# A change to a kernel

A Trainium2 kernel in Tile for eight cores. Each change is traced through the code before it is run; then its result is given, and at the end why.

## The inputs

From the reference program:

~~~python
kernel_name = 'mk_adaln_ffn_d1_seqx_r4_e3c43f'
~~~

The reference program's inputs, by name, type and shape, before any split over the cores:

~~~text
x: bfloat16 [16, 256, 512]
cond_2048: bfloat16 [16, 512]
L0_cond_W_emb: bfloat16 [512, 1024]
L0_cond_b_emb: bfloat16 [1024]
L0_cond_g_norm: bfloat16 [512]
L0_cond_W_qkv: bfloat16 [512, 1536]
L0_cond_g_q: bfloat16 [32]
L0_cond_g_k: bfloat16 [32]
L0_cond_W_out: bfloat16 [512, 512]
L0_ffn_w_fc: bfloat16 [2048, 512]
L0_ffn_w_proj: bfloat16 [512, 2048]
~~~

## The kernel

This version passes the check below.

~~~python
import ml_dtypes
import numpy as np
from concourse import mybir
import concourse.bass as bass
from concourse.libnrt import ArmIdentity
from concourse.kernels.custom_comms.operand import get_peer_info
BF = mybir.dt.bfloat16
F32 = mybir.dt.float32
ALU = mybir.AluOpType
ACT = mybir.ActivationFunctionType
AX = mybir.AxisListType
ALL8 = ("core_a", "core_b", "hbm")
GROUPS = [list(range(8))]
EPS = 1e-6
LOGIT_SAFE = 64.0
CLIP = (128.0 - 1e-6) / 128.0
def input_shard_spec():
    return {
        "x": (ALL8, None, None),
        "cond_2048": (ALL8, None),
        "L0_ffn_w_fc": (ALL8, None),
        "L0_ffn_w_proj": (None, ALL8),
    }
def kernel(tc, ins, outs):
    nc = tc.nc
    x_d, cond_d = ins["x"], ins["cond_2048"]
    wemb_d, bemb_d, gn_d = ins["L0_cond_W_emb"], ins["L0_cond_b_emb"], ins["L0_cond_g_norm"]
    wqkv_d, gq_d, gk_d, wout_d = ins["L0_cond_W_qkv"], ins["L0_cond_g_q"], ins["L0_cond_g_k"], ins["L0_cond_W_out"]
    wfc_d, wproj_d = ins["L0_ffn_w_fc"], ins["L0_ffn_w_proj"]
    out_d = outs[0]
    const_np = np.zeros((128, 288), np.float32)
    const_np[:, 0:128] = np.eye(128)
    for p in range(128):
        const_np[p, 128 + p // 32] = 1.0 / 32
        for u in range(4):
            const_np[32 * u + p // 32, 160 + p] = 1.0
    const_d = nc.inline_tensor(const_np.astype(ml_dtypes.bfloat16), name="consts")
    def follow(later, earlier):
        tc.add_manual_dep(later.ins, earlier.ins.name, mybir.DependencyInfo(mybir.DependencyClass.NoSync, mybir.DependencyReason.DATA), reason="issue order")
    with tc.sbuf_pool(name="sb", bufs=1) as sb, tc.sbuf_pool(name="wk", bufs=2) as wk, tc.sbuf_pool(name="w1", bufs=1) as w1, tc.psum_pool(name="ps", bufs=2) as ps:
        with tc.manual_schedule(engines={mybir.EngineType.PE}):
            nc.scalar.preload_act_table_set("natural_log_exp_and_others")
            small = sb.tile([20, 128], BF, name="small")
            gsm = sb.tile([2, 128], BF, name="gsm")
            consts = sb.tile([128, 288], BF, name="consts_sb")
            xt = sb.tile([128, 4, 512], BF, name="xt")
            wemb = sb.tile([128, 4, 1024], BF, name="wemb", tag="early")
            wqkv = sb.tile([128, 4, 1536], BF, name="wqkv")
            wfp = sb.tile([128, 2, 1024], BF, name="wfp")
            wout = sb.tile([128, 4, 512], BF, name="wout")
            wemb_v = wemb_d[:, :].rearrange("(c p) n -> p c n", p=128)
            wqkv_v = wqkv_d[:, :].rearrange("(c p) n -> p c n", p=128)
            x_v = x_d[:, :, :].rearrange("b (t p) d -> p b t d", p=128)
            nc.scalar.dma_start(out=small[0:8, :], in_=cond_d[:, :].rearrange("b (c p) -> (b c) p", p=128))
            nc.scalar.dma_start(out=small[8:16, :], in_=bemb_d[:].rearrange("(c p) -> c p", p=128))
            nc.scalar.dma_start(out=small[16:20, :], in_=gn_d[:].rearrange("(c p) -> c p", p=128))
            nc.sync.dma_start(out=xt[:, 0:2, :], in_=x_v[:, 0])
            nc.sync.dma_start(out=consts[:, 0:128], in_=const_d[:, 0:128])
            nc.sync.dma_start(out=xt[:, 2:4, :], in_=x_v[:, 1])
            nc.sync.dma_start(out=wemb[:, 0:2, :], in_=wemb_v[:, 0:2, :])
            nc.sync.dma_start(out=wemb[:, 2:4, :], in_=wemb_v[:, 2:4, :])
            nc.sync.dma_start(out=gsm[0:1, :].rearrange("o (r d) -> o r d", r=4), in_=gq_d[:].unsqueeze(0).unsqueeze(0).broadcast_to((1, 4, 32)))
            nc.sync.dma_start(out=gsm[1:2, :].rearrange("o (r d) -> o r d", r=4), in_=gk_d[:].unsqueeze(0).unsqueeze(0).broadcast_to((1, 4, 32)))
            nc.sync.dma_start(out=wqkv[:, :, 0:256], in_=wqkv_v[:, :, 0:256])
            nc.sync.dma_start(out=wqkv[:, :, 512:768], in_=wqkv_v[:, :, 512:768])
            nc.sync.dma_start(out=consts[:, 128:288], in_=const_d[:, 128:288])
            nc.sync.dma_start(out=wfp[:, 0, :].rearrange("p (a b) -> p a b", a=2), in_=wfc_d[:, :].rearrange("(a p) d -> p a d", p=128))
            nc.sync.dma_start(out=wfp[:, 1, :].rearrange("p (a b) -> p a b", a=4), in_=wproj_d[:, :].rearrange("(a p) d -> p a d", p=128))
            for col, n in ((1024, 512), (256, 256), (768, 256)):
                nc.sync.dma_start(out=wqkv[:, :, col:col + n], in_=wqkv_v[:, :, col:col + n])
            nc.sync.dma_start(out=wout[:], in_=wout_d[:, :].rearrange("(c p) n -> p c n", p=128))
            ident = consts[:, 0:128]
            blk = consts[:, 128:160]
            sel = consts[:, 160:288]
            ones = sb.tile([128, 512], BF, name="ones")
            nc.vector.memset(ones[:], 1.0)
            onesf = sb.tile([128, 128], F32, name="onesf")
            nc.vector.memset(onesf[:], 1.0)
            epst = sb.tile([128, 1], F32, name="epst")
            nc.vector.memset(epst[:], EPS)
            halfn = sb.tile([128, 4], F32, name="halfn")
            nc.gpsimd.memset(halfn[:], -0.5)
            p_warm = ps.tile([128, 1024], F32, name="p_warm", tag="big")
            def warm(n, src):
                for _ in range(n):
                    nc.tensor.matmul(p_warm[:, 0:256], ones[:, 0:128], src[:, 0:256], start=True, stop=True)
            ssq = sb.tile([128, 4], F32, name="ssq")
            rx = sb.tile([128, 4], F32, name="rx")
            xs = sb.tile([128, 4, 512], BF, name="xs")
            for b in range(2):
                for t in (2 * b, 2 * b + 1):
                    junk = w1.tile([128, 512], BF, name="junk", tag="junk")
                    nc.scalar.activation(junk[:], xt[:, t, :], ACT.Square, accum_out=ssq[:, t:t + 1])
                bs = slice(2 * b, 2 * b + 2)
                nc.scalar.activation(rx[:, bs], ssq[:, bs], ACT.Ln, bias=epst[:], scale=1.0 / 512)
                nc.scalar.activation(rx[:, bs], rx[:, bs], ACT.Exp, scale=-0.5)
                for t in (2 * b, 2 * b + 1):
                    nc.vector.tensor_scalar(xs[:, t, :], xt[:, t, :], rx[:, t:t + 1], None, ALU.mult)
            warm(24, ones)
            p_small = ps.tile([128, 20], BF, name="p_small", tag="sm")
            nc.tensor.transpose(p_small[:], small[0:20, :], ident[0:20, 0:20])
            smT = sb.tile([128, 20], F32, name="smT")
            nc.vector.tensor_copy(smT[:], p_small[:])
            condT = sb.tile([128, 8], BF, name="condT")
            nc.vector.tensor_copy(condT[:], p_small[:, 0:8])
            xm = sb.tile([128, 4, 512], BF, name="xm")
            p_xs = []
            for b in range(2):
                p_x = ps.tile([128, 4, 256], BF, name="p_x", tag="mid")
                for c in range(4):
                    for t in range(2):
                        nc.tensor.transpose(p_x[:, c, t * 128:(t + 1) * 128], xs[:, 2 * b + t, c * 128:(c + 1) * 128], ident)
                p_xs.append(p_x)
            p_ss = ps.tile([128, 8, 2], F32, name="p_ss", tag="sm")
            for j in range(8):
                for c in range(4):
                    nc.tensor.matmul(p_ss[:, j, :], wemb[:, c, j * 128:(j + 1) * 128], condT[:].rearrange("p (b c) -> p c b", b=2)[:, c, :], start=(c == 0), stop=(c == 3))
            ss = sb.tile([128, 8, 2], F32, name="ss")
            nc.vector.tensor_tensor(ss[:], p_ss[:], smT[:, 8:16].unsqueeze(2).broadcast_to((128, 8, 2)), ALU.add)
            aa = sb.tile([128, 4, 2], F32, name="aa")
            nc.vector.scalar_tensor_tensor(aa[:], ss[:, 0:4, :], 1.0, smT[:, 16:20].unsqueeze(2).broadcast_to((128, 4, 2)), ALU.add, ALU.mult)
            warm(14, xs[:, 3, :])
            for b in range(2):
                bt = slice(b * 256, (b + 1) * 256)
                for c in range(4):
                    if c % 2 == 0 or (b, c) == (1, 3):
                        last_v = nc.vector.tensor_scalar(xm[:, c, bt], p_xs[b][:, c, :], aa[:, c, b:b + 1], ss[:, 4 + c, b:b + 1], ALU.mult, ALU.add)
                    else:
                        last_a = nc.scalar.activation(xm[:, c, bt], p_xs[b][:, c, :], ACT.Identity, scale=aa[:, c, b:b + 1], bias=ss[:, 4 + c, b:b + 1])
            p_g = ps.tile([128, 2], BF, name="p_g", tag="sm")
            nc.tensor.transpose(p_g[:], gsm[:], ident[0:2, 0:2])
            gT = sb.tile([128, 2], F32, name="gT")
            nc.vector.tensor_copy(gT[:], p_g[:])
            gqk = sb.tile([128, 1], F32, name="gqk")
            nc.vector.tensor_tensor(gqk[:], gT[:, 0:1], gT[:, 1:2], ALU.mult)
            gqkb = sb.tile([128, 1], BF, name="gqkb")
            nc.vector.tensor_copy(gqkb[:], gqk[:])
            p_gr = ps.tile([1, 128], F32, name="p_gr", tag="sm")
            nc.tensor.matmul(p_gr[:], gqkb[:], ident, start=True, stop=True)
            gmax = sb.tile([1, 1], F32, name="gmax")
            nc.vector.tensor_reduce(gmax[:], p_gr[:], AX.X, ALU.max, apply_absolute_value=True)
            flag = sb.tile([1, 1], mybir.dt.int32, name="flag")
            nc.vector.tensor_scalar(flag[:], gmax[:], LOGIT_SAFE / 32.0 ** 0.5, None, ALU.is_gt)
            unsafe = nc.values_load(flag[0:1, 0:1], min_val=0, max_val=1)
            asum = sb.tile([128, 2], F32, name="asum")
            allsum = sb.tile([1, 8, 2], F32, name="allsum")
            gam = sb.tile([128, 2], F32, name="gam")
            thr = sb.tile([128, 2], F32, name="thr")
            nthr = sb.tile([128, 2], F32, name="nthr")
            wT = sb.tile([128, 2, 1024], BF, name="wT")
            wall = sb.tile([128, 8, 2048], BF, name="wall")
            def w_sum():
                junkw = w1.tile([128, 1024], BF, name="junkw", tag="junk")
                follow(nc.vector.tensor_reduce(asum[:, 0:1], wfp[:, 0, :], AX.X, ALU.add, apply_absolute_value=True), last_v)
                follow(nc.scalar.activation(junkw[:], wfp[:, 1, :], ACT.Abs, accum_out=asum[:, 1:2]), last_a)
                p_as = ps.tile([128, 2], F32, name="p_as", tag="sm")
                nc.tensor.matmul(p_as[:], onesf[:], asum[:], start=True, stop=True)
                mysum = sb.tile([1, 2], F32, name="mysum")
                nc.vector.tensor_copy(mysum[:], p_as[0:1, :])
                with tc.collective(replica_groups=GROUPS, shared_outs=[allsum[:]], sems=1) as cc:
                    (recv,) = cc.sems
                    inc = cc.remote_dma_broadcast_einops(allsum[:], mysum[:], remote_sem=recv, repeat="R p f -> S p R f")
                    cc.wait_inc(recv, inc, acquire=[allsum[:]])
            def w_thr():
                p_gm = ps.tile([128, 8, 2], F32, name="p_gm", tag="sm")
                nc.tensor.matmul(p_gm[:].rearrange("p a b -> p (a b)"), onesf[0:1, :], allsum[:].rearrange("p a b -> p (a b)"), start=True, stop=True)
                gsum = sb.tile([128, 2], F32, name="gsum")
                nc.vector.tensor_reduce(gsum[:], p_gm[:].rearrange("p a b -> p b a"), AX.X, ALU.add)
                nc.vector.tensor_scalar(gam[:], gsum[:], 1.0 / (2048 * 512), None, ALU.mult)
                nc.vector.tensor_scalar(thr[:], gam[:], EPS, 0.5, ALU.add, ALU.mult)
                nc.vector.tensor_scalar(nthr[:], thr[:], -1.0, None, ALU.mult)
            def w_ternary(i):
                eng = nc.vector
                neg = wk.tile([128, 1024], BF, name="neg", tag="hc")
                eng.tensor_scalar(neg[:], wfp[:, i, :], nthr[:, i:i + 1], None, ALU.is_lt)
                pos = wk.tile([128, 1024], BF, name="pos", tag="hh")
                eng.tensor_scalar(pos[:], wfp[:, i, :], thr[:, i:i + 1], None, ALU.is_gt)
                return pos, neg
            def w_sub(pn):
                wtn = wk.tile([128, 1024], BF, name="wtn", tag="hT")
                nc.vector.tensor_tensor(wtn[:], pn[0][:], pn[1][:], ALU.subtract)
                return wtn
            def w_trans(i, wtn):
                p_w = ps.tile([128, 1024], BF, name="p_w", tag="mid")
                if i == 0:
                    for c in range(4):
                        for a in range(2):
                            nc.tensor.transpose(p_w[:, c * 256 + a * 128:c * 256 + (a + 1) * 128], wtn[:, a * 512 + c * 128:a * 512 + (c + 1) * 128], ident)
                    nc.vector.tensor_copy(wT[:, i, :], p_w[:])
                else:
                    for c in range(2):
                        for a in range(4):
                            nc.tensor.transpose(p_w[:, c * 512 + a * 128:c * 512 + (a + 1) * 128], wtn[:, a * 256 + c * 128:a * 256 + (c + 1) * 128], ident)
                    nc.vector.tensor_copy(wT[:, i, :], p_w[:])
            def w_send():
                with tc.collective(replica_groups=GROUPS, shared_outs=[wall[:]], sems=1) as cc:
                    (recv,) = cc.sems
                    inc = cc.remote_dma_broadcast_einops(wall[:], wT[:].rearrange("p a b -> p (a b)"), remote_sem=recv, repeat="R p f -> S p R f")
                    cc.wait_inc(recv, inc, acquire=[wall[:]])
            qT = sb.tile([128, 4, 512], BF, name="qT")
            kT = sb.tile([128, 4, 512], BF, name="kT")
            vt = sb.tile([128, 4, 512], BF, name="vt")
            oT = sb.tile([128, 4, 512], BF, name="oT")
            def emit_v(t, act=False):
                p_v = ps.tile([128, 512], F32, name="p_v", tag="mid")
                for c in range(4):
                    nc.tensor.matmul(p_v[:], xm[:, c, t * 128:(t + 1) * 128], wqkv[:, c, 1024:1536], start=(c == 0), stop=(c == 3))
                if act:
                    nc.scalar.copy(vt[:, t, :], p_v[:])
                else:
                    nc.vector.tensor_copy(vt[:, t, :], p_v[:])
            raws, rss = {}, {}
            pqs = {}
            def qk_a(g, parts=(0, 1)):
                if 0 in parts:
                    raws[g] = sb.tile([128, 2, 512], BF, name=f"raw{g}"), wk.tile([128, 2, 512], BF, name="sq")
                    pqs[g] = ps.tile([128, 2, 512], F32, name="p_q", tag="big")
                for i in parts:
                    col = i * 512 + g * 128
                    for c in range(4):
                        nc.tensor.matmul(pqs[g][:, i, :], wqkv[:, c, col:col + 128], xm[:, c, :], start=(c == 0), stop=(c == 3))
            def qk_r(g):
                rw, sq = raws[g]
                if g != 3:
                    nc.scalar.copy(rw[:], pqs[g][:])
                else:
                    nc.vector.tensor_copy(rw[:], pqs[g][:])
                nc.vector.tensor_tensor(sq[:], rw[:], rw[:], ALU.mult)
            def qk_m(gs):
                n = 64 * len(gs)
                p_ms = ps.tile([128, 512], F32, name="p_ms", tag="sm")
                for u in range(2 * len(gs)):
                    nc.tensor.matmul(p_ms[32 * u:32 * u + 32, :], blk, raws[gs[u // 2]][1][:, u % 2, :], start=True, stop=True, tile_position=(0, 32 * u))
                lnm = wk.tile([128, 512], F32, name="lnm", tag="h")
                nc.scalar.activation(lnm[0:n, :], p_ms[0:n, :], ACT.Ln, bias=epst[0:n, :])
                rs = wk.tile([128, 512], BF, name="rs")
                nc.scalar.activation(rs[0:n, :], lnm[0:n, :], ACT.Exp, scale=-0.5)
                for k, g in enumerate(gs):
                    rss[g] = rs, 2 * k
            def qk_b(g):
                rs, u0 = rss[g]
                pbs = [ps.tile([128, 512], F32, name="p_b", tag="mid") for i in range(2)]
                for i in range(2):
                    r = slice(32 * (u0 + i), 32 * (u0 + i) + 32)
                    nc.tensor.matmul(pbs[i][:], sel[r, :], rs[r, :], start=True, stop=True, tile_position=(32 * (u0 + i), 0))
                nc.vector.tensor_tensor(qT[:, g, :], raws[g][0][:, 0, :], pbs[0][:], ALU.mult)
                nc.vector.scalar_tensor_tensor(kT[:, g, :], raws[g][0][:, 1, :], gqk[:], pbs[1][:], ALU.mult, ALU.mult)
            live = {}
            def L(b, g, hps=(0, 1)):
                for hp in hps:
                    p_l = ps.tile([128, 2, 2, 256], F32, name="p_l", tag="big")
                    for kt in range(2):
                        k0 = b * 256 + kt * 128
                        for j2 in range(2):
                            j = hp * 2 + j2
                            r = slice(32 * j, 32 * j + 32)
                            nc.tensor.matmul(p_l[:, j2, kt, :], kT[r, g, k0:k0 + 128], qT[r, g, b * 256:(b + 1) * 256], start=True, stop=True, tile_position=(32 * j, 0))
                    pt = wk.tile([128, 2, 2, 256], BF, name=f"pt{hp}")
                    exp_ops.append(nc.scalar.activation(pt[:], p_l[:], ACT.Exp, scale=32.0 ** -0.5))
                    live.setdefault((b, g), []).append(pt)
            exp_ops = []
            def P(b, g, fill=0):
                pts = live.pop((b, g))
                p_o = ps.tile([128, 2, 256], F32, name="p_o", tag="sm")
                for _ in range(fill):
                    nc.tensor.matmul(p_o[:].rearrange("p a b -> p (a b)"), ident, ones[:], start=True, stop=True)
                for z in range(2):
                    for kt in range(2):
                        for j in range(4):
                            r = slice(32 * j, 32 * j + 32)
                            h = 4 * g + j
                            w = vt[:, 2 * b + kt, h * 32:(h + 1) * 32] if z == 0 else ones[:, 0:32]
                            nc.tensor.matmul(p_o[r, z, :], w, pts[j // 2][:, j % 2, kt, :], start=(kt == 0), stop=(kt == 1), tile_position=(0, 32 * j))
                rec = wk.tile([128, 256], F32, name="rec")
                if (b, g) in ((0, 2),):
                    nc.vector.reciprocal(rec[:], p_o[:, 1, :])
                else:
                    lns = wk.tile([128, 256], F32, name="lns")
                    nc.scalar.activation(lns[:], p_o[:, 1, :], ACT.Ln)
                    exp_ops.append(nc.scalar.activation(rec[:], lns[:], ACT.Exp, scale=-1.0))
                nc.vector.tensor_tensor(oT[:, g, b * 256:(b + 1) * 256], rec[:], p_o[:, 0, :], ALU.mult)
            def attend_with_max():
                for b in range(2):
                    for g in range(4):
                        for qt in range(2):
                            q0 = b * 256 + qt * 128
                            p_l = ps.tile([128, 4, 256], F32, name="p_lm", tag="big")
                            for j in range(4):
                                r = slice(32 * j, 32 * j + 32)
                                nc.tensor.matmul(p_l[:, j, :], qT[r, g, q0:q0 + 128], kT[r, g, b * 256:(b + 1) * 256], start=True, stop=True, tile_position=(32 * j, 0))
                            mx = wk.tile([128, 3, 4], F32, name="mx")
                            nc.vector.tensor_reduce(mx[:, 0, :], p_l[:], AX.X, ALU.max)
                            nc.vector.tensor_scalar(mx[:, 0, :], mx[:, 0, :], -(32.0 ** -0.5), None, ALU.mult)
                            pe = wk.tile([128, 4, 256], BF, name="pe", tag="pt0")
                            for j in range(4):
                                nc.scalar.activation(pe[:, j, :], p_l[:, j, :], ACT.Exp, scale=32.0 ** -0.5, bias=mx[:, 0, j:j + 1], accum_out=mx[:, 1, j:j + 1])
                            nc.vector.reciprocal(mx[:, 2, :], mx[:, 1, :])
                            p_t = ps.tile([128, 8, 128], BF, name="p_tm", tag="mid")
                            for u in range(8):
                                nc.tensor.transpose(p_t[:, u, :], pe[:, u // 2, (u % 2) * 128:(u % 2 + 1) * 128], ident)
                            peT = wk.tile([128, 8, 128], BF, name="peT", tag="pt1")
                            nc.scalar.copy(peT[:], p_t[:])
                            p_o = ps.tile([128, 4, 32], F32, name="p_om", tag="sm")
                            for u in range(8):
                                h = 4 * g + u // 2
                                nc.tensor.matmul(p_o[:, u // 2, :], peT[:, u, :], vt[:, 2 * b + u % 2, h * 32:(h + 1) * 32], start=(u % 2 == 0), stop=(u % 2 == 1))
                            om = wk.tile([128, 4, 32], BF, name="om")
                            nc.vector.tensor_tensor(om[:], p_o[:], mx[:, 2, :].unsqueeze(2).broadcast_to((128, 4, 32)), ALU.mult)
                            p_ot = ps.tile([128, 128], BF, name="p_ot", tag="mid")
                            nc.tensor.transpose(p_ot[:], om[:].rearrange("p a b -> p (a b)"), ident)
                            nc.vector.tensor_copy(oT[:, g, q0:q0 + 128], p_ot[:])
            xhT = sb.tile([128, 4, 512], BF, name="xhT")
            mv1 = sb.tile([128, 4, 2], F32, name="mv1")
            r1 = sb.tile([128, 4], F32, name="r1")
            s1 = sb.tile([128, 4], F32, name="s1")
            xhs = {}
            def rstd(out, var, scale, gamma):
                nc.gpsimd.tensor_scalar(out, var, scale, EPS, ALU.mult, ALU.add)
                nc.gpsimd.tensor_tensor(out, out, halfn[:, 0:1], ALU.pow)
                nc.gpsimd.tensor_tensor(out, out, gamma, ALU.mult)
            def absmax(ga):
                nc.vector.tensor_scalar(ga[:, 0:1], ga[:, 2:3], CLIP, ga[:, 3:4], ALU.mult, ALU.max)
                nc.vector.tensor_scalar(ga[:, 1:2], ga[:, 0:1], -1.0, None, ALU.mult)
            def emit_y(t):
                p_y = ps.tile([128, 512], F32, name="p_y", tag="mid")
                for c in range(4):
                    nc.tensor.matmul(p_y[:], oT[:, c, t * 128:(t + 1) * 128], wout[:, c, :], start=(c == 0), stop=False)
                for c in range(4):
                    nc.tensor.matmul(p_y[:, c * 128:(c + 1) * 128], oT[:, c, t * 128:(t + 1) * 128], ident, start=False, stop=(c == 3))
                st = wk.tile([128, 6], F32, name="st")
                nc.vector.bn_stats(st[:], p_y[:])
                nc.vector.bn_aggr(mv1[:, t, :], st[:])
                rstd(s1[:, t:t + 1], mv1[:, t, 1:2], 1.0, gam[:, 0:1])
                xc = wk.tile([128, 512], BF, name="xc")
                ga = wk.tile([128, 4], F32, name="ga")
                nc.vector.tensor_scalar(xc[:], p_y[:], mv1[:, t, 0:1], -1e30, ALU.subtract, ALU.max, accum_out=ga[:, 2:3])
                junkm = w1.tile([128, 512], BF, name="junkm", tag="junkm")
                nc.vector.tensor_scalar(junkm[:], xc[:], -CLIP, -1e30, ALU.mult, ALU.max, accum_out=ga[:, 3:4])
                absmax(ga)
                xh = wk.tile([128, 512], BF, name="xh")
                nc.vector.tensor_scalar(xh[:], xc[:], ga[:, 0:1], ga[:, 1:2], ALU.min, ALU.max)
                xhs[t] = xh
            def y_trans(t):
                p_t = ps.tile([128, 4, 128], BF, name="p_t", tag="mid")
                for c in range(4):
                    nc.tensor.transpose(p_t[:, c, :], xhs[t][:, c * 128:(c + 1) * 128], ident)
                nc.scalar.copy(xhT[:, :, t * 128:(t + 1) * 128], p_t[:])
            wfcv = wall[:, :, 0:1024].rearrange("p r (c o) -> p r c o", c=4)
            wprv = wall[:, :, 1024:2048].rearrange("p r (c o) -> p r c o", c=2)
            pieces = [(0, 0, 512), (1, 0, 512), (2, 0, 512), (3, 0, 256), (3, 256, 512)]
            gat = [sb.tile([128, 8, c1 - c0], BF, name=f"gat{k}", tag=("gat0", "gat1", "gat2", "early", "gat4")[k]) for k, (_, c0, c1) in enumerate(pieces)]
            res = sb.tile([128, 4, 512], BF, name="res")
            out_v = out_d[:, :, :].rearrange("(r b) (t p) d -> p b t r d", b=2, p=128)
            hst, hhs, hTs, pfs = {}, {}, {}, {}
            def fc(t, half):
                if half == 0:
                    hst[t] = wk.tile([128, 2, 1024], BF, name="h"), wk.tile([128, 2], F32, name="hs")
                h, hs = hst[t]
                p_h = ps.tile([128, 2, 512], F32, name="p_h", tag="big")
                for q in range(2):
                    r = (half * 2 + q) * 2
                    for c in range(4):
                        nc.tensor.matmul(p_h[:, q, :].rearrange("p (a b) -> p a b", a=2), xhT[:, c, t * 128:(t + 1) * 128], wfcv[:, r:r + 2, c, :], start=(c == 0), stop=(c == 3))
                gl = nc.scalar.activation(h[:, half, :], p_h[:].rearrange("p a b -> p (a b)"), ACT.Gelu, scale=s1[:, t:t + 1], accum_out=hs[:, half:half + 1])
                for e in exp_ops[-2:]:
                    follow(gl, e)
                if half == 0:
                    return
                m2 = wk.tile([128, 1], F32, name="m2")
                nc.vector.tensor_scalar(m2[:], hs[:, 0:1], hs[:, 1:2], 1.0 / 2048, ALU.add, ALU.mult)
                hc = wk.tile([128, 2048], BF, name="hc")
                ga = wk.tile([128, 4], F32, name="ga2")
                nc.vector.tensor_scalar(hc[:], h[:].rearrange("p a b -> p (a b)"), m2[:], -1e30, ALU.subtract, ALU.max, accum_out=ga[:, 2:3])
                junkm = w1.tile([128, 2048], BF, name="junkm2", tag="junkm")
                nc.vector.tensor_scalar(junkm[:], hc[:], -CLIP, -1e30, ALU.mult, ALU.max, accum_out=ga[:, 3:4])
                absmax(ga)
                hh = wk.tile([128, 2048], BF, name="hh")
                nc.vector.tensor_scalar(hh[:], hc[:], ga[:, 0:1], ga[:, 1:2], ALU.min, ALU.max)
                hhs[t] = hh, hc
            s2 = sb.tile([128, 4], F32, name="s2")
            def var(t):
                vs = wk.tile([128, 1], F32, name="vs")
                junk2 = w1.tile([128, 2048], BF, name="junk2", tag="junk")
                nc.scalar.activation(junk2[:], hhs[t][1][:], ACT.Square, accum_out=vs[:])
                rstd(s2[:, t:t + 1], vs[:], 1.0 / 2048, gam[:, 1:2])
            def T(t):
                hh = hhs[t][0]
                hTs[t] = hT = wk.tile([128, 16, 128], BF, name="hT")
                for q in range(2):
                    p_t = ps.tile([128, 8, 128], BF, name="p_t2", tag="mid")
                    for c in range(8):
                        nc.tensor.transpose(p_t[:, c, :], hh[:, (q * 8 + c) * 128:(q * 8 + c + 1) * 128], ident)
                    nc.scalar.copy(hT[:, q * 8:(q + 1) * 8, :], p_t[:])
            def proj(t, half):
                if half == 0:
                    pfs[t] = ps.tile([128, 512], F32, name="p_f", tag="sm")
                for c in range(8 * half, 8 * half + 8):
                    nc.tensor.matmul(pfs[t][:], hTs[t][:, c, :], wprv[:, c // 2, c % 2, :], start=(c == 0), stop=(c == 15))
                if half == 1:
                    finish(t, t, 0, 512)
            def proj_cols(t, k, c0, c1):
                pf = ps.tile([128, 512], F32, name="p_f", tag="sm")
                for c in range(16):
                    nc.tensor.matmul(pf[:, 0:c1 - c0], hTs[t][:, c, :], wprv[:, c // 2, c % 2, c0:c1], start=(c == 0), stop=(c == 15))
                pfs[t] = pf
                finish(t, k, c0, c1)
            def finish(t, k, c0, c1):
                nc.vector.scalar_tensor_tensor(res[:, t, c0:c1], pfs[t][:, 0:c1 - c0], s2[:, t:t + 1], xt[:, t, c0:c1], ALU.mult, ALU.add)
                cc = box[0]
                recv = cc.sems[k]
                for arm in tc.SwitchCoreId([mybir.EngineType.Pool, mybir.EngineType.SP], n=128):
                    rank = arm.logical % 8
                    base = arm.logical - rank
                    if rank == 0:
                        total = 0
                        for r in range(1, 8):
                            pr = get_peer_info(_pa_of(base + r), arm.pa)
                            total += bin(pr.peer_dma_mask).count("1")
                        cc.wait_entry_barrier(synchronizes=[gat[k][:]])
                        nc.sync.dma_start(out=out_v[:, t // 2, t % 2, 0, c0:c1], in_=res[:, t, c0:c1])
                        cc.wait_inc(recv, total, acquire=[gat[k][:, 1:8, :]])
                        nc.sync.dma_start(out=out_v[:, t // 2, t % 2, 1:8, c0:c1], in_=gat[k][:, 1:8, :])
                    else:
                        peer = get_peer_info(arm.pa, _pa_of(base))
                        cc.remote_dma(gat[k][:, rank, :], res[:, t, c0:c1], remote_sem=recv, pid=peer.peer_pid, routing_id=peer.peer_routing_id, dma_engine_mask=peer.peer_dma_mask)
            box = []
            qk_a(0)
            qk_r(0)
            w_sum()
            qk_a(1)
            qk_r(1)
            qk_m([0])
            qk_a(2)
            qk_b(0)
            qk_m([1])
            with tc.manual_schedule(engines={mybir.EngineType.Activation, mybir.EngineType.DVE}):
                qk_r(2)
                qk_a(3, (0,))
                L(0, 0, (0,))
                w_thr()
                qk_m([2])
                pn = w_ternary(0)
                qk_a(3, (1,))
                qk_r(3)
                wt0 = w_sub(pn)
                L(0, 0, (1,))
                emit_v(0, True)
                L(1, 0, (0,))
                emit_v(1)
                L(1, 0, (1,))
                qk_b(1)
                wt1 = w_sub(w_ternary(1))
                P(0, 0)
                qk_m([3])
                emit_v(2, True)
                L(0, 1, (0,))
                w_trans(0, wt0)
                emit_v(3, True)
                L(0, 1, (1,))
                w_trans(1, wt1)
                w_send()
                qk_b(2)
                P(1, 0)
                L(0, 2, (0,))
                qk_b(3)
                L(0, 2, (1,))
                P(0, 1, 1)
                L(0, 3)
                P(0, 2, 2)
                L(1, 1)
                P(0, 3, 2)
                L(1, 2)
                emit_y(0)
                P(1, 1, 2)
                L(1, 3)
                emit_y(1)
                P(1, 2, 2)
                P(1, 3, 2)
                y_trans(0)
                y_trans(1)
                with tc.If(unsafe == 1):
                    attend_with_max()
                    emit_y(0)
                    y_trans(0)
                    emit_y(1)
                    y_trans(1)
                nc.scalar.preload_act_table_set("gelu_and_others")
                fc(0, 0)
                emit_y(2)
                emit_y(3)
                fc(0, 1)
                fc(1, 0)
                y_trans(2)
                fc(1, 1)
                y_trans(3)
                with tc.collective(replica_groups=GROUPS, shared_outs=[g[:] for g in gat], sems=5) as cc:
                    box.append(cc)
                    fc(2, 0)
                    T(0)
                    var(0)
                    fc(2, 1)
                    T(1)
                    proj(0, 0)
                    proj(0, 1)
                    var(1)
                    fc(3, 0)
                    fc(3, 1)
                    T(2)
                    proj(1, 0)
                    proj(1, 1)
                    proj(2, 0)
                    var(2)
                    T(3)
                    proj(2, 1)
                    var(3)
                    proj_cols(3, 3, 0, 256)
                    proj_cols(3, 4, 256, 512)
_PA = {}
def _pa_of(logical):
    if not _PA:
        for k in range(128):
            a = ArmIdentity(k, n=128)
            _PA[a.logical] = a.pa
    return _PA[logical]
~~~

## The check

Each version is built for the chip and then run in the instruction-level simulator with its race detector on. The run must end, and the outputs must be finite and agree with the reference within bounds. A version can fail by a data race, a semaphore race, a deadlock, NaN or inf, wrong values, a read of memory that it has not written, or a refusal by the build. The simulator fills memory that was never written with NaN and refuses most reads of bytes that still belong to an earlier tile. Tile gives a tile its slot at its first write; tiles of one tag take their slots in the order in which the code first writes them, while other ready work may be reordered; a deadlock over slots is found when the kernel is built.

## Change 1, to the kernel above

~~~diff
--- before.py
+++ after.py
@@ -12,7 +12,7 @@
 ALL8 = ("core_a", "core_b", "hbm")
 GROUPS = [list(range(8))]
 EPS = 1e-6
-LOGIT_SAFE = 64.0
+LOGIT_SAFE = 1.0
 CLIP = (128.0 - 1e-6) / 128.0
 def input_shard_spec():
     return {
~~~

### Trace

1. The diff has one hunk. `LOGIT_SAFE` goes from 64.0 to 1.0. It touches no buffer, tag, shape or semaphore directly; it is the immediate in `nc.vector.tensor_scalar(flag[:], gmax[:], LOGIT_SAFE / 32.0 ** 0.5, None, ALU.is_gt)`, which feeds `unsafe` and `tc.If(unsafe == 1)`.

2. Threshold. Before: 64 / 5.657 = 11.31. After: 1 / 5.657 = 0.177. `gmax` is the largest |g_q·g_k| over 128 lanes (32 values repeated four times). The drawn gains are not printed. For norm gains near one the product is near one: below 11.31, above 0.177. The flag therefore turns from 0 to 1, and the body of the `If` runs for the first time. Every core computes the flag from `gq_d` and `gk_d`, which are not in the shard spec, so all eight cores agree.

3. Can the newly run body deadlock over slots or fail to build? It was traced and scheduled with the old constant too; only an immediate differs. `pe` has tag `pt0` with 4·256·2 = 2048 bytes, equal to `pt0`'s 2·2·256·2; `peT` has 8·128·2 = 2048 in `pt1`. PSUM: `p_lm` 4096 bytes in `big`, `p_tm` 2048 in `mid`, `p_om` 512 in `sm`. These fit the existing slots, so nothing grows.

4. Are the values right? First trip b=0, g=0, qt=0: `p_l[q, j, k]` is q·k for head j over 256 keys. `mx[:, 0]` becomes -max/5.657 and is the bias of `Exp`; `mx[:, 1]` receives the row sums, `mx[:, 2]` their reciprocals. `p_t` block u = 2j + kt is transposed from `pe[:, j, kt*128:...]`, and the second matmul pairs it with `vt[:, 2*b + u % 2, ...]`. That matches head 4g + u//2. `om` is scaled by the reciprocals, transposed to (j d) × q and stored in `oT[:, g, 0:128]`. The last trip b=1, g=3, qt=1 writes columns 384:512. The algebra equals the softmax of the fast path.

5. Does the `p_o` accumulation lose bits? For u=0 start, u=1 finishes; u=2 starts a new group in the same bank at columns 32:64. The earlier group is already complete, so clearing its bits costs nothing. Closed.

6. Are the repeated `emit_y(0)` and `emit_y(1)` sound? They rewrite `mv1`, `s1` and `xhs[0]`, `xhs[1]`; `y_trans` rewrites `xhT[:, :, 0:256]` ahead of `fc(0, 0)`. `gam` was set in `w_thr`. `emit_y(2)` and `emit_y(3)` read the new `oT` afterwards. The gelu table preload follows the `If`, and each `Exp` precedes it. Closed.

7. Do the score matmuls collide in PSUM? The line is `nc.tensor.matmul(p_l[:, j, :], qT[r, g, q0:q0 + 128], kT[r, g, ...], ..., tile_position=(32 * j, 0))` into `ps.tile([128, 4, 256], F32)`. Each j covers 256·4 = 1024 bytes. j=0 occupies bytes 0–1023 and j=1 bytes 1024–2047: both in the first 2 KiB bank, all 128 partitions. j=2 and j=3 share the second bank. Row tiles are 0, 32, 64, 96, all distinct.

8. Compare `L`: `p_l[:, j2, kt, :]` gives each j2 512 floats, a full bank, so j2=0 and j2=1 write different banks. `qk_b` likewise gives each row tile its own `p_b`. `qk_m` and `P` share banks only across column tiles. Only the fallback puts two row tiles in one bank.

9. Does anything order j=0 before j=1? Both are TensorE, consecutive, with no wait between them. The Trainium skill's PSUM page says different row tiles may not access one bank at the same time, that software must synchronise them, and that such writes raise a collision at four or more fp32 columns; here there are 256. The skill's TensorE page says matmuls in different row groups start about 4 ns apart and run concurrently. Queue order therefore does not separate the writes. It recurs on all 16 trips, twice each.

10. Weighing. The flag very likely flips, the arithmetic of the branch closes, and the slots close. The remaining fault is the pair of row tiles in one bank, met at the first trip of `attend_with_max`. Whether the detector models concurrency inside TensorE is not shown in the code, so a pass stays possible; the forecast is a PSUM bank conflict.

Verdict before the run: it fails with a data race (chance of passing: 42 in 100).

### Result

The version failed with a data race.

~~~text
concourse.bass_interp.WorkerRaceCondition: Worker process crashed during simulation: 1 (exit code 1), 2 (exit code 1), 3 (exit code 1), 4 (exit code 1), 5 (exit code 1), 6 (exit code 1), 7 (exit code 1), 8 (exit code 1)
Worker 1 raised bass_rust.PsumBankConflict: PSUM bank conflict (core 0): PE WRITE(p_lm_865) and the earlier PE WRITE(p_lm_865) both use PSUM bank 0, partitions 0-31, and nothing orders them: the earlier instruction is PE instruction #796 and engine PE is only synchronized with PE instructions through #706. PSUM collision: two Tensor Engine matmuls from different row tiles (stationary operands at SBUF partitions 0 and 32, tiling mode 32x128) write the same PSUM bank quadrant (partitions 0-127 and 0-127) without ordering. The PE array runs different row tiles of one tiling mode concurrently; on  [cut]
Prior Instruction I-866 :  PE Matmult out=[dt.float32@p_lm_865_set:[[1024, 128], [1, 256]]] in=[dt.bfloat16@kT_308_set:[[2048, 32], [1, 256]], dt.bfloat16@qT_307_set:[[2048, 32], [1, 128]]] start_tensor_calc=True stop_tensor_calc=True tile_size=(32, 128) tile_position=(0, 0) ldweights=False  layer=timed_kernel
Current Instruction I-867 :  PE Matmult out=[dt.float32@p_lm_865_set+256:[[1024, 128], [1, 256]]] in=[dt.bfloat16@kT_308_set+65536:[[2048, 32], [1, 256]], dt.bfloat16@qT_307_set+65536:[[2048, 32], [1, 128]]] start_tensor_calc=True stop_tensor_calc=True tile_size=(32, 128) tile_position=(32, 0) ldweights=False  layer=timed_kernel
Prior Instruction Traceback:
File "kernel.py", line 482, in kernel
attend_with_max()
File "kernel.py", line 290, in attend_with_max
nc.tensor.matmul(p_l[:, j, :], qT[r, g, q0:q0 + 128], kT[r, g, b * 256:(b + 1) * 256], start=True, stop=True, tile_position=(32 * j, 0))
~~~

## Trying a fix

Steps 7 to 9 already found this: PE I-866 and I-867 write `p_lm_865` at offsets 0 and 256 floats, both in PSUM bank 0, from row tiles (0, 0) and (32, 0), unordered. Each row tile needs its own bank, as in `L`; the j=2 and j=3 pair needs it too.

~~~diff
--- before.py
+++ after.py
@@ -285,14 +285,18 @@
                         for qt in range(2):
                             q0 = b * 256 + qt * 128
-                            p_l = ps.tile([128, 4, 256], F32, name="p_lm", tag="big")
-                            for j in range(4):
-                                r = slice(32 * j, 32 * j + 32)
-                                nc.tensor.matmul(p_l[:, j, :], qT[r, g, q0:q0 + 128], kT[r, g, b * 256:(b + 1) * 256], start=True, stop=True, tile_position=(32 * j, 0))
                             mx = wk.tile([128, 3, 4], F32, name="mx")
-                            nc.vector.tensor_reduce(mx[:, 0, :], p_l[:], AX.X, ALU.max)
-                            nc.vector.tensor_scalar(mx[:, 0, :], mx[:, 0, :], -(32.0 ** -0.5), None, ALU.mult)
                             pe = wk.tile([128, 4, 256], BF, name="pe", tag="pt0")
-                            for j in range(4):
-                                nc.scalar.activation(pe[:, j, :], p_l[:, j, :], ACT.Exp, scale=32.0 ** -0.5, bias=mx[:, 0, j:j + 1], accum_out=mx[:, 1, j:j + 1])
+                            for hp in range(2):
+                                p_l = ps.tile([128, 2, 512], F32, name="p_lm", tag="big")
+                                for j2 in range(2):
+                                    j = 2 * hp + j2
+                                    r = slice(32 * j, 32 * j + 32)
+                                    nc.tensor.matmul(p_l[:, j2, 0:256], qT[r, g, q0:q0 + 128], kT[r, g, b * 256:(b + 1) * 256], start=True, stop=True, tile_position=(32 * j, 0))
+                                js = slice(2 * hp, 2 * hp + 2)
+                                nc.vector.tensor_reduce(mx[:, 0, js], p_l[:, :, 0:256], AX.X, ALU.max)
+                                nc.vector.tensor_scalar(mx[:, 0, js], mx[:, 0, js], -(32.0 ** -0.5), None, ALU.mult)
+                                for j2 in range(2):
+                                    j = 2 * hp + j2
+                                    nc.scalar.activation(pe[:, j, :], p_l[:, j2, 0:256], ACT.Exp, scale=32.0 ** -0.5, bias=mx[:, 0, j:j + 1], accum_out=mx[:, 1, j:j + 1])
                             nc.vector.reciprocal(mx[:, 2, :], mx[:, 1, :])
                             p_t = ps.tile([128, 8, 128], BF, name="p_tm", tag="mid")
~~~

Each head's scores now start a 2 KiB bank of their own, and the two `big` slots give four banks to four row tiles. A slot is reused only after both `Exp` reads of its pair, which follow the matmuls. The tile stays at 4096 bytes, so PSUM does not grow, and only columns 0:256 are read. What remains is that the rest of the fallback has never been executed before, so an order or value fault there could still appear. Chance of passing: 85 in 100.

The patched version passed the check.

The run confirms that the whole fallback now ends with outputs in bounds; the patched version was not run on a chip. The patch cures the fault: no bank takes scores from two row tiles between reads. It keeps `LOGIT_SAFE = 1.0`. It gives up the spare `big` slot, and reduces and scales the maxima twice per trip. The printed code shows no other such place.

## Why change 1 failed

The deciding rule is in the Trainium skill's PSUM page: different row tiles must not write one bank × quadrant at once, and software must separate them. Before the change only the branch not being taken protected these lines; the same matmuls were already built.

The run would go wrong on a chip too: the PSUM page reports a measured error 1004 for such writes at four or more fp32 columns, and there are 256 here.

The trace in hindsight. The forecast was right; steps 7 to 9 decided it and hold. Step 2 rested on a guess about the drawn gains, which are not printed; the branch's execution in the first result settles it. Step 10's doubt whether the detector models concurrency inside TensorE is settled by the message. The values judged sound in steps 4 to 6 did not reach an output in the failing version; the patched version ran them, with its scores laid out by pairs of heads, and passed.

To carry over. When a changed constant can switch on a branch that never ran, check that branch's matmuls in full: for each PSUM bank × quadrant, list the row tiles of one tiling mode that write it and look for what orders their writes, since TensorE queue order does not separate different row tiles of one tiling mode.
